# A change to a kernel

A Trainium2 kernel in raw Bass. Each change is traced through the code before it is run; then its result is given, and at the end why.

## The inputs

From the reference program:

~~~python
kernel_name = 'mk_xattn_seq_d4_seqx_r4_14c2b4'
~~~

The reference program's inputs, by name, type and shape:

~~~text
x: float32 [8, 256, 512]
ctx_2048: float32 [8, 256, 512]
mask_BxS2_ik0: int32 [8, 256]
L0_xattn_ln1_w: float32 [512]
L0_xattn_ln1_b: float32 [512]
L0_xattn_ln2_w: float32 [512]
L0_xattn_ln2_b: float32 [512]
L0_xattn_maa_x: float32 [512]
L0_xattn_maa_w1: float32 [512, 160]
L0_xattn_maa_w2: float32 [5, 32, 512]
L0_xattn_maa_stack: float32 [1, 5, 512]
L0_xattn_time_decay: float32 [512]
L0_xattn_td_w1: float32 [512, 64]
L0_xattn_td_w2: float32 [64, 512]
L0_xattn_u: float32 [32, 16, 1]
L0_xattn_Wr: float32 [512, 512]
L0_xattn_Wk: float32 [512, 512]
L0_xattn_Wv: float32 [512, 512]
L0_xattn_Wg: float32 [512, 512]
L0_xattn_Wo: float32 [512, 512]
L0_xattn_gn_w: float32 [512]
L0_xattn_gn_b: float32 [512]
L0_xattn_ffn_maa_k: float32 [512]
L0_xattn_ffn_maa_r: float32 [512]
L0_xattn_Wfk: float32 [512, 512]
L0_xattn_Wfr: float32 [512, 512]
L0_xattn_Wfv: float32 [512, 512]
L1_xattn_q_w: float32 [512, 512]
L1_xattn_q_b: float32 [512]
L1_xattn_kv_w: float32 [512, 1024]
L1_xattn_kv_b: float32 [1024]
L1_xattn_out_w: float32 [512, 512]
L1_xattn_out_b: float32 [512]
L1_xattn_postnorm_w: float32 [512]
L1_xattn_mlp_w1: float32 [512, 2048]
L1_xattn_mlp_b1: float32 [2048]
L1_xattn_mlp_w2: float32 [2048, 512]
L1_xattn_mlp_b2: float32 [512]
L2_xattn_ln1_w: float32 [512]
L2_xattn_ln1_b: float32 [512]
L2_xattn_ln2_w: float32 [512]
L2_xattn_ln2_b: float32 [512]
L2_xattn_maa_x: float32 [512]
L2_xattn_maa_w1: float32 [512, 160]
L2_xattn_maa_w2: float32 [5, 32, 512]
L2_xattn_maa_stack: float32 [5, 512]
L2_xattn_time_decay: float32 [512]
L2_xattn_decay_w1: float32 [512, 64]
L2_xattn_decay_w2: float32 [64, 512]
L2_xattn_faaaa: float32 [32, 16]
L2_xattn_Wr: float32 [512, 512]
L2_xattn_Wk: float32 [512, 512]
L2_xattn_Wv: float32 [512, 512]
L2_xattn_Wg: float32 [512, 512]
L2_xattn_Wo: float32 [512, 512]
L2_xattn_gn_w: float32 [512]
L2_xattn_gn_b: float32 [512]
L2_xattn_ffn_maa_k: float32 [512]
L2_xattn_ffn_maa_r: float32 [512]
L2_xattn_ffn_Wk: float32 [512, 512]
L2_xattn_ffn_Wr: float32 [512, 512]
L2_xattn_ffn_Wv: float32 [512, 512]
L3_xattn_w_q: float32 [512, 512]
L3_xattn_w_k: float32 [512, 512]
L3_xattn_w_v: float32 [512, 512]
L3_xattn_w_o: float32 [512, 512]
L3_xattn_alpha: float32 []
~~~

## The kernel

This version passes the check below. Parts that the changes do not touch are left out, as marked.

~~~python
import numpy as np
from contextlib import ExitStack
import concourse.bass as bass
from concourse import mybir
F32 = mybir.dt.float32
F32R = mybir.dt.float32r
I32 = mybir.dt.int32
ALU = mybir.AluOpType
ACT = mybir.ActivationFunctionType
AX = mybir.AxisListType.X
P = 128
E = 512
NC = E // P
B = 8
T = 256
TT = T // P
S = 16
HT = P // S
DM = 32
DD = 64
NG = 16
EPS = 1e-5
(LN1W, LN1B, MAAX, MAAK, MAAW, MAAV, MAAR, MAAG, DECAY, BONUS,
 GNW, GNB, LN2W, LN2B, FMK, FMR) = range(16)
NPAR = 16
(A_XK, C_OT, A_XW, A_PK, A_XR, A_PD1, C_GNT, A_XG, A_PD2, A_PR, C_WO, A_XV, A_PG, C_XT, A_PV,
 C_FR, A_CF, C_FK, F_XT, A_VT, C_FV, F_W1) = range(22)
NJ = 22
IN_C = (C_OT, C_GNT, C_WO, C_XT, C_FR, C_FK, C_FV)
IN_F = (F_XT, F_W1)
# ... lines 31 to 37 stand in the diff
    return n * per + k
def wait(eng, sem, value):
    if not (isinstance(value, int) and value <= 0):
        eng.wait_ge(sem, value)
def wait_apart(eng, s, sem, value):
    eng.wait_ge(sem, value)
    eng.nop().then_inc(s["parted"], 1)
def in_step(t, j):
    return 0 <= (t - 1 if j in IN_C else t + 2 if j in IN_F else t + 1) < B
class Step:
    def __init__(self, layer, t, u=None):
        tt = t if u is None else u * 2 + t
        self.first_t, self.t, self.parity = t, tt, t % 2
        self.wkv, self.behind = 0 <= t < B, in_step(t, C_OT)
        self.ahead, self.first = in_step(t, A_XK), in_step(t, F_XT)
        self.nb, self.nc = tt + B * layer, tt + (B * layer - 1)
        self.na, self.nf = tt + (B * layer + 1), tt + (B * layer + 2)
# ... lines 55 to 59 left out
    def job(self, j):
        return self.jobs + sum(in_step(self.first_t, i) for i in range(j + 1))
    def fills_before(self, j):
        return self.fills[j % 2] + sum(in_step(self.first_t, i) for i in range(j % 2, j, 2))
    def read(self, j):
        return self.fills_before(j) + 1
def pipeline(eng, layer, body):
    for t in (-2, -1, 0):
        body(Step(layer, t))
    with eng.Fori(0, 2) as u:
        body(Step(layer, 1, u))
# ... lines 71 to 78 stand in the diff
            return ctx.enter_context(nc.sbuf_tensor(tag + name, shape, dt))
        wr, wk, wv, wg, wo = (sb(n, [P, NC, E]) for n in ("wr", "wk", "wv", "wg", "wo"))
        wfk, wfr, wfv = (sb(n, [P, NC, E]) for n in ("wfk", "wfr", "wfv"))
        w1 = sb("w1", [P, NC, 5 * DM])
        w2 = sb("w2", [P, E])
        w2g = sb("w2g", [P, E])
        td1 = sb("td1", [P, NC, DD])
        td2 = sb("td2", [P, E])
        par = sb("par", [P, NPAR, NC])
# ... lines 88 to 100 stand in the diff
        c0, c1, xr = (sb(n, [P, 1024]) for n in ("c0", "c1", "xr"))
        ext2 = sb("ext2", [P, NC, T + 1])
        th = sb("th", [P, 4, T])
        thg = sb("thg", [P, T])
        td = sb("td", [P, T])
        small = sb("small", [P, 384])
        norms = {w: (small[:, o:o + 12].rearrange("p (a b) -> p a b", a=2),
                     small[:, o + 16:o + 20].rearrange("p (a b) -> p a b", a=2),
                     small[:, o + 24:o + 26], small[:, o + 28:o + 30]) for w, o in (("1", 0), ("2", 32))}
        hsum = small[:, 64:128]
        hvar = small[:, 128:192]
        hve = small[:, 192:256]
        hrs = small[:, 256:320]
        coef = small[:, 320:384]
        nhalf = k["nhalf"]
        def cm(x):
# ... lines 117 to 124 stand in the diff
        def step_end(eng, st):
            eng.nop().then_inc(s["step_done"], 1)
            wait_apart(eng, s, s["step_done"], up_to(st.steps, 5, 5))
        def job_of(st, j):
            return D[j % 2], dcm[j % 2]
        with nc.Block() as block:
            @block.sync
            def _(sp):
                def load(sem, *pairs):
                    for dst, name in pairs:
                        sp.dma_start(dst[:, :, :], w[name].rearrange("(c p) n -> p c n", p=P)).then_inc(s[sem], 16)
                sp.dma_start(par[:, :, :], w["par"]).then_inc(s["weights"], 16)
                load("weights", (w1, "w1"))
                def load_ahead():
                    sp.dma_start(w2[:, :], w["w2"][0:P, :]).then_inc(s["weights_a"], 16)
                    sp.wait_ge(s["zeros"], up_to(layer, 7, 2))
                    sp.dma_start(w2g[0:DM, :], w["w2"][P:P + DM, :]).then_inc(s["weights_a"], 16)
                    sp.dma_start(td2[0:DD, :], w["td2"]).then_inc(s["weights_a"], 16)
# ... lines 143 to 159 stand in the diff
                        sp.dma_start(xd[st.t - 1], tm(xr)).then_inc(s["x_stored"], 16)
                        sp.wait_ge(s["x_stored"], up_to(st.nc, 16, 16))
                    step_end(sp, st)
                pipeline(sp, layer, body)
            @block.tensor
            def _(pe):
                pe.wait_ge(s["weights"], up_to(layer, 16 * 2, 16 * 2))
                pe.wait_ge(s["zeros"], up_to(layer, 7, 7))
                def free(st, j):
                    wait(pe, s[f"free{j % 2}"], st.fills_before(j))
# ... lines 170 to 192 left out
                def dense(st, j):
# ... lines 194 to 203 left out
                    elif j == C_XT:
                        pe.wait_ge(s["normed2"], up_to(st.nc, 2, 2))
                        m = transposes_cm(dc, tm(c1))
                    elif j == C_FR:
                        pe.wait_ge(s["mix2"], up_to(st.nc, 8, 4))
                        m = product_tm(dt_, wfr, cm(c1))
                    elif j == C_FK:
                        pe.wait_ge(s["mix2"], up_to(st.nc, 8, 8))
                        m = product_cm(dc, wfk, cm(c1))
                    elif j == C_FV:
                        pe.wait_ge(s["kk"], up_to(st.nc, 1, 1))
# ... lines 215 to 218 left out
                    elif j == F_W1:
                        pe.wait_ge(s["mix0"], up_to(st.nf, 4, 4))
# ... lines 221 to 225 left out
                    elif j in MIXES:
                        f = MIXES[j][0]
                        pe.wait_ge(s["tanh1"], up_to(st.na, 5, 5))
# ... lines 229 to 232 left out
                    elif j in (A_PK, A_PV, A_PR, A_PG):
                        turn, wt = {A_PK: (0, wk), A_PR: (2, wr), A_PG: (3, wg), A_PV: (4, wv)}[j]
                        pe.wait_ge(s["mixed"], up_to(st.na, 5, turn + 1))
                        m = product_cm(dc, wt, cm((m0, m1)[turn % 2]))
                    elif j == A_PD1:
                        pe.wait_ge(s["mixed"], up_to(st.na, 5, 2))
                        for c in range(NC):
                            m = pe.matmul(dt_[0:DD, 0, 0:T], td1[:, c, :], cm(m1)[:, c, :], start=(c == 0), stop=(c == NC - 1))
                    elif j == A_PD2:
                        pe.wait_ge(s["tanh_d"], up_to(st.na, 1, 1))
                        for o in range(NC):
                            m = pe.matmul(dc[:, o, :], td2[:, o * P:(o + 1) * P], td[:, :], start=True, stop=True)
                    elif j == A_CF:
                        pe.wait_ge(s["ruk"], up_to(st.na, 4, 4))
                        for tt in range(TT):
                            for c in range(NC):
                                m = pe.matmul(dt_[:, 0, (tt * NC + c) * HT:(tt * NC + c + 1) * HT],
                                              cm(a0)[:, c, tt * P:(tt + 1) * P], head8[:, :], start=True, stop=True)
                    elif j == A_VT:
# ... lines 252 to 277 stand in the diff
                    if st.first_t == -1:
# ... lines 279 to 289 stand in the diff
                        if st.wkv and g >= 1:
                            reduce_heads(st, g - 1)
                    if st.wkv:
                        reduce_heads(st, NG - 1)
                        pe.wait_ge(s["reduced"], up_to(st.nb, NG, NG))
                    pe.wait_ge(s["dense"], st.job(NJ - 1))
                    step_end(pe, st)
                pipeline(pe, layer, body)
            @block.scalar
            def _(act):
                act.wait_ge(s["weights"], up_to(layer, 16 * 2, 16 * 2))
                act.wait_ge(s["zeros"], up_to(layer, 7, 7))
                def dense(st, j):
                    dt_, dc = job_of(st, j)
                    q = st.parity
                    def made():
                        act.wait_ge(s["dense"], st.job(j))
                    fr = s[f"free{j % 2}"]
# ... lines 308 to 311 left out
                    elif j == C_GNT:
# ... lines 313 to 316 left out
                        m.then_inc(fr, 1)
                    elif j in (C_XT, F_XT):
                        dst, lw, lb, row, batch = ((ext2, LN2W, LN2B, 0, st.t - 1) if j == C_XT
# ... lines 320 to 326 left out
                        m.then_inc(fr, 1)
                    elif j == C_FR:
                        made()
                        act.wait_ge(s["mix2"], up_to(st.nc, 8, 8))
                        act.activation(tm(c0), dt_[:, :, :], ACT.Tanh, scale=0.5).then_inc(fr, 1)
                    elif j == C_FK:
                        made()
                        act.activation(cm(c1), dc, ACT.Relu).then_inc(fr, 1)
                        act.wait_ge(fr, st.read(j))
                        act.activation(c1[:, :], c1[:, :], ACT.Square).then_inc(s["kk"], 1)
                    elif j == F_W1:
                        made()
                        for f in range(4):
                            act.activation(th[f * DM:(f + 1) * DM, f, :], dt_[f * DM:(f + 1) * DM, 0, 0:T],
                                           ACT.Tanh).then_inc(s["tanh1"], 1)
                        act.activation(thg[0:DM, :], dt_[0:DM, 0, T:2 * T], ACT.Tanh).then_inc(s["tanh1"], 1)
                        act.wait_ge(s["tanh1"], up_to(st.nf, 5, 5))
                        act.nop().then_inc(fr, 1)
                    elif j == A_PK:
                        made()
                        act.activation(kT[1 - q][:, :, :], dc, ACT.Copy).then_inc(fr, 1)
                    elif j == A_PR:
                        made()
                        act.activation(rT[1 - q][:, :, :], dc, ACT.Copy).then_inc(fr, 1)
                    elif j == A_PD1:
                        made()
                        act.activation(td[0:DD, :], dt_[0:DD, 0, 0:T], ACT.Tanh).then_inc(s["tanh_d"], 1)
                        act.wait_ge(s["tanh_d"], up_to(st.na, 1, 1))
                        act.nop().then_inc(fr, 1)
                    elif j == A_PD2:
                        made()
                        for c in range(NC):
                            m = act.activation(cm(a0)[:, c, :], dc[:, c, :], ACT.Exp, bias=par[:, DECAY, c:c + 1])
                        m.then_inc(fr, 1)
                        act.wait_ge(fr, st.read(j))
                        act.activation(decay[1 - q][:, :, 1:T + 1], cm(a0), ACT.Exp, scale=-1.0).then_inc(s["decay"], 1)
                    elif j == A_PV:
                        made()
# ... lines 365 to 371 stand in the diff
                        act.activation(cm(a0), dc, ACT.Tanh, scale=0.5).then_inc(s["g_tanh"], 1)
                def wkv(st, g):
                    c, jg = g // 4, g % 4
# ... lines 375 to 392 stand in the diff
                            wkv(st, g)
                            if g % 4 == 1 and g >= 4:
                                read_o(st, g // 4 - 1)
                        for j in SLOTS[g]:
                            if in_step(st.first_t, j):
                                dense(st, j)
                    if st.wkv:
                        read_o(st, NC - 1)
                        act.wait_ge(s["o_read"], up_to(st.nb, NC, NC))
# ... lines 402 to 408 stand in the diff
                pipeline(act, layer, body)
            @block.gpsimd
            def _(pool):
                pool.memset(w2g[:, :], 0.0).then_inc(s["zeros"], 1)
                pool.memset(td2[:, :], 0.0).then_inc(s["zeros"], 1)
                pool.memset(th[:, :, :], 0.0).then_inc(s["zeros"], 1)
                pool.memset(thg[:, :], 0.0).then_inc(s["zeros"], 1)
                pool.memset(td[:, :], 0.0).then_inc(s["zeros"], 1)
                pool.memset(decay[0][:, :, 0:1], 0.0).then_inc(s["zeros"], 1)
                pool.memset(decay[1][:, :, 0:1], 0.0).then_inc(s["zeros"], 1)
                def inverse_root(ssem, var, tmp, out, n, scale):
                    pool.tensor_scalar(tmp, var, scale, EPS, ALU.mult, ALU.add).then_inc(ssem, 1)
                    pool.wait_ge(ssem, up_to(n, 2, 1))
                    pool.tensor_tensor(out, tmp, nhalf[:, :], ALU.pow).then_inc(ssem, 1)
                def dense(st, j):
                    q = st.parity
                    if j == C_WO:
                        _, mv, vare, rstd = norms["2"]
                        wait_apart(pool, s, s["moments2"], up_to(st.nc, 2, 2))
                        inverse_root(s["rstd2"], mv[:, :, 1], vare, rstd, st.nc, 1.0)
                    elif j in MIXES:
                        turn = MIXES[j][1]
# ... lines 431 to 456 stand in the diff
                            inverse_root(s["rstd1"], mv[:, :, 1], vare, rstd, st.nf, 1.0)
                        for j in SLOTS[g]:
                            if in_step(st.first_t, j):
# ... lines 460 to 469 stand in the diff
                    if st.first:
                        pool.wait_ge(s["rstd1"], up_to(st.nf, 2, 2))
                    step_end(pool, st)
                pipeline(pool, layer, body)
            @block.vector
            def _(dve):
                dve.wait_ge(s["weights"], up_to(layer, 16 * 2, 16 * 2))
# ... lines 477 to 483 left out
                def normalise(x, out, n, which):
# ... lines 485 to 487 left out
                    for tt in range(TT):
                        dve.tensor_scalar(out[:, tt, :], x[:, tt, :], mv[:, tt, 0:1], rstd[:, tt:tt + 1],
                                          ALU.subtract, ALU.mult).then_inc(s["normed" + which], 1)
                def inverse_root(sem, n, x, half, y):
# ... lines 492 to 502 left out
                def shift(src, out, sem):
                    dve.tensor_tensor(cm(out), src[:, :, 0:T], src[:, :, 1:T + 1], ALU.subtract).then_inc(sem, 1)
                def mix(out, shifted, src, coef_row, sem):
                    for c in range(NC):
                        dve.scalar_tensor_tensor(out=cm(out)[:, c, :], in0=cm(shifted)[:, c, :],
                                                 scalar=par[:, coef_row, c:c + 1], in1=src[:, c, 1:T + 1],
                                                 op0=ALU.mult, op1=ALU.add).then_inc(sem, 1)
                def dense(st, j):
                    dt_, dc = job_of(st, j)
                    q = st.parity
                    def made():
                        dve.wait_ge(s["dense"], st.job(j))
                    def read(j):
                        dve.wait_ge(s[f"free{j % 2}"], st.read(j))
                    fr = s[f"free{j % 2}"]
                    if j == C_OT:
# ... lines 519 to 524 left out
                        m.then_inc(fr, 1)
# ... lines 526 to 533 left out
                    elif j == C_GNT:
                        read(j)
                        dve.scalar_tensor_tensor(out=cm(c0), in0=cm(c0), scalar=0.5, in1=gT[1 - q][:, :, :],
                                                 op0=ALU.mult, op1=ALU.mult).then_inc(s["gated"], 1)
                    elif j == C_WO:
                        made()
                        dve.wait_ge(s["x_residual"], up_to(st.nc, 16, 16))
                        dve.tensor_tensor(tm(xr), tm(xr), dt_[:, :, :], ALU.add).then_inc(fr, 1)
# ... lines 542 to 544 left out
                    elif j == C_XT:
                        read(j)
                        shift(ext2, c0, s["shifted2"])
                        dve.wait_ge(s["shifted2"], up_to(st.nc, 1, 1))
# ... lines 549 to 552 left out
                    elif j == C_FV:
                        made()
                        read(C_FR)
                        dve.scalar_tensor_tensor(out=tm(c0), in0=tm(c0), scalar=1.0, in1=dt_[:, :, :],
                                                 op0=ALU.add, op1=ALU.mult).then_inc(fr, 1)
                        read(j)
                        dve.scalar_tensor_tensor(out=xr[:, :], in0=c0[:, :], scalar=0.5, in1=xr[:, :],
                                                 op0=ALU.mult, op1=ALU.add).then_inc(s["x_new"], 1)
                    elif j == F_XT:
                        read(j)
                        shift(ext, sx, s["shifted1"])
                        dve.wait_ge(s["shifted1"], up_to(st.nf, 1, 1))
                        mix(m0, sx, ext, MAAX, s["mix0"])
                    elif j in MIXES:
                        f, turn, last = MIXES[j]
                        made()
                        if turn >= 2:
                            dve.wait_ge(s["dense"], st.job(last))
                        for c in range(NC):
                            m = dve.scalar_tensor_tensor(out=cm((m0, m1)[turn % 2])[:, c, :], in0=dc[:, c, :],
                                                         scalar=par[:, MAAK + f, c:c + 1], in1=cm(sx)[:, c, :],
                                                         op0=ALU.add, op1=ALU.mult).then_inc(s["shift_mixed"], 1)
                        dve.wait_ge(s["shift_mixed"], up_to(st.na, 20, 4 * turn + 4))
                        dve.nop().then_inc(fr, 1)
                    elif j == A_PG:
                        dve.wait_ge(s["g_tanh"], up_to(st.na, 1, 1))
                        dve.scalar_tensor_tensor(out=gT[1 - q][:, :, :], in0=cm(a0), scalar=1.0, in1=dc,
                                                 op0=ALU.add, op1=ALU.mult).then_inc(fr, 1)
                        read(j)
                        read(A_PR)
                        read(A_PK)
                        for c in range(NC):
                            dve.scalar_tensor_tensor(out=cm(a0)[:, c, :], in0=rT[1 - q][:, c, :],
                                                     scalar=par[:, BONUS, c:c + 1], in1=kT[1 - q][:, c, :],
                                                     op0=ALU.mult, op1=ALU.mult).then_inc(s["ruk"], 1)
                    elif j == A_CF:
                        made()
                        dve.tensor_copy(coef, dt_[:, 0, 0:TT * NC * HT]).then_inc(fr, 1)
# ... lines 591 to 623 stand in the diff
                            wkv(st, g)
                        if st.behind and g == 1:
                            dve.wait_ge(s["squared"], up_to(st.nc, 1, 1))
                            dve.tensor_reduce(hvar, oP[:, :, :].rearrange("p c (h j) -> p (c h) j", j=S), AX, ALU.add)\
                               .then_inc(s["hvar"], 1)
                            dve.wait_ge(s["hvar"], up_to(st.nc, 1, 1))
                            dve.tensor_scalar(hve, hvar, 1.0 / S, EPS, ALU.mult, ALU.add).then_inc(s["hve"], 1)
                            dve.wait_ge(s["hve"], up_to(st.nc, 1, 1))
                            inverse_root(s["hrs"], st.nc, hve, hvar, hrs)
                        if st.first and C_FK in SLOTS[g]:
                            dve.wait_ge(s["x_loaded"], up_to(st.nf, 16, 16))
                            moments(tm(a0), st.nf, "1")
                        for j in SLOTS[g]:
                            if in_step(st.first_t, j):
                                dense(st, j)
                        if st.first and F_XT in SLOTS[(g + 1) % NG]:
                            if st.ahead:
# ... lines 641 to 647 stand in the diff
                        dve.wait_ge(s["mix0"], up_to(st.nf, 4, 4))
                    if st.behind:
# ... lines 650 to 660 stand in the diff
KT = KEYS // P
F = 2048
NF = F // P
RMS_EPS = 1e-6
MASKED = -3e38
QB, KB, VB, PW, B1 = 0, NC, 2 * NC, 3 * NC, 4 * NC
L_Q, L_KX, L_VX, L_P = 0, 1, 2, 3
# ... lines 668 to 677 left out
    before = sum(i % 2 in buffers for i in L_NEXT) if not isinstance(n, int) or n >= 0 else 0
# ... lines 679 to 681 left out
def latent_layer(nc, k, s, w, ctx_dram, mask, x_src, x_dst):
    ident, nhalf = k["ident"], k["nhalf"]
    with ExitStack() as ctx:
        def sb(name, shape, dt=F32):
            return ctx.enter_context(nc.sbuf_tensor("l_" + name, shape, dt))
# ... lines 687 to 700 left out
        kT = sb("kT", [P, NC, KEYS])
        v = sb("v", [P, KT, E])
        probs = [[sb(f"probs{i}{j}", [P, KEYS]) for j in range(TT)] for i in range(2)]
        ring = sb("ring", [P, 8, KT, T])
# ... lines 705 to 711 left out
        D, V, O = k["D"], k["V"], k["O"]
# ... lines 713 to 721 left out
        xs = x_src.rearrange("b (s p) e -> b p s e", p=P)
# ... lines 723 to 735 left out
        with nc.Block() as block:
            @block.sync
            def _(sp):
# ... lines 739 to 750 left out
                def batch(n):
# ... lines 752 to 769 left out
            def _(pe):
                pe.wait_ge(s["l_weights"], 16 * 6)
                pe.wait_ge(s["l_zeros"], 2)
                def batch(n):
                    def free(j):
# ... lines 775 to 903 left out
            def _(act):
                act.wait_ge(s["l_weights"], 16 * 6)
                def batch(n):
# ... lines 907 to 986 left out
            def _(pool):
# ... lines 988 to 990 left out
                def batch(n, first):
# ... lines 992 to 1012 left out
            def _(dve):
                dve.wait_ge(s["l_weights"], 16 * 6)
                dve.wait_ge(s["l_zeros"], 2)
                def batch(n):
# ... lines 1017 to 1086 left out
        self.n, self.parity = (n if u is None else u * 2 + n), n % 2
# ... lines 1088 to 1101 left out
def cross_layer(nc, k, s, w, ctx_dram, x_src, out):
    ident = k["ident"]
    scale = float(E) ** -0.5
    with ExitStack() as ctx:
        def sb(name, shape, dt=F32):
            return ctx.enter_context(nc.sbuf_tensor("x_" + name, shape, dt))
# ... lines 1108 to 1114 left out
        cT, xT, kT = pair("cT", [P, NC, T]), pair("xT", [P, NC, T]), pair("kT", [P, NC, T])
# ... lines 1116 to 1120 left out
        D, S_, PT_ = k["D"], k["V"], k["O"]
        dcm = [d[:, :, :].rearrange("p b (c t) -> p (b c) t", t=T) for d in D]
        cs = ctx_dram.rearrange("b (s p) e -> b p s e", p=P)
        xs = x_src.rearrange("b (s p) e -> b p s e", p=P)
# ... lines 1125 to 1135 left out
        with nc.Block() as block:
            @block.sync
            def _(sp):
# ... lines 1139 to 1142 left out
                def batch(b):
# ... lines 1144 to 1157 left out
            def _(pe):
# ... lines 1159 to 1171 left out
                def batch(b):
                    def free(j):
# ... lines 1174 to 1233 left out
            def _(act):
                for i, dst in enumerate((wkq, wvo)):
                    for half in range(2):
                        act.wait_ge(s["x_dense"], 2 * i + half + 1)
                        act.activation(dst[:, 2 * half:2 * half + 2, :], D[half][:, :, :], ACT.Copy)\
                           .then_inc(s[f"x_free{half}"], 1)
                def batch(b):
                    def copy(j, dst):
                        i = b.buffer(j)
                        act.wait_ge(s["x_dense"], b.made(j))
                        act.activation(dst[:, :, :], dcm[i], ACT.Copy).then_inc(s[f"x_free{i}"], 1)
# ... lines 1245 to 1251 left out
                    if b.this:
                        act.wait_ge(s["x_dense"], b.made(X_PT))
                        for kt in range(TT):
                            act.activation(pT[:, kt, :], PT_[kt][:, 0:T], ACT.Copy).then_inc(s["x_pt_read"], 1)
# ... lines 1256 to 1261 left out
            def _(dve):
                dve.wait_ge(s["x_weights_v"], 16 * 3)
                def batch(b):
                    def made(j):
                        dve.wait_ge(s["x_dense"], b.made(j))
                    if b.this:
# ... lines 1268 to 1271 left out
                        dve.tensor_scalar(neg, top, -scale, None, ALU.mult).then_inc(s["x_neg"], 1)
                    if b.more:
                        made(X_CT)
                        dve.tensor_copy(cT[1 - b.parity][:, :, :], dcm[0]).then_inc(s["x_free0"], 1)
                    if b.this:
# ... lines 1277 to 1279 left out
                        dve.tensor_scalar(gain, inv, alpha[:, 0:1], None, ALU.mult).then_inc(s["x_gain"], 1)
# ... lines 1281 to 1283 left out
                        for tt in range(TT):
                            dve.scalar_tensor_tensor(out=y[b.parity][:, tt, :], in0=D[1][:, tt, :],
                                                     scalar=gain[:, tt:tt + 1], in1=xtok[b.parity][:, tt, :],
                                                     op0=ALU.mult, op1=ALU.add).then_inc(s["x_y"], 1)
                        dve.wait_ge(s["x_y"], up_to(b.n, TT, TT))
                        dve.nop().then_inc(s["x_free1"], 1)
                    if b.more:
                        made(X_V)
                        dve.tensor_copy(v[1 - b.parity][:, :, :], D[0][:, :, :]).then_inc(s["x_free0"], 1)
# ... lines 1293 to 1302 stand in the diff
CROSS_SEMS = """x_batch_done x_weights x_weights_v x_ctx x_x x_dense x_free0 x_free1 x_exp x_pt_read x_top x_neg
x_inv x_gain x_y x_out""".split()
def four_layers(nc, t, out):
    scratch = [nc.dram_tensor(f"x_after_{i}", [B, T, E], F32, kind="Internal").ap() for i in range(3)]
# ... lines 1307 to 1356 stand in the diff
    }
    for i, pre, names in ((0, "L0_xattn_", ("td_w1", "td_w2", "u", "Wfk", "Wfr", "Wfv")),
                          (1, "L2_xattn_", ("decay_w1", "decay_w2", "faaaa", "ffn_Wk", "ffn_Wr", "ffn_Wv"))):
        td1, td2, u, fk, fr, fv = (a[pre + n] for n in names)
        g = lambda n: a[pre + n]
        stack = g("maa_stack").reshape(5, E)
# ... lines 1363 to 1369 stand in the diff
    kvw, kvb = g("kv_w").reshape(E, E, 2), g("kv_b").reshape(E, 2)
    t |= {"l_wq": g("q_w"), "l_wk": kvw[:, :, 0], "l_wv": kvw[:, :, 1], "l_wo": g("out_w"), "l_w1": g("mlp_w1"),
          "l_w2": g("mlp_w2"),
          "l_par": np.concatenate([cols(v) for v in (g("q_b"), kvb[:, 0], kvb[:, 1], g("postnorm_w"), g("mlp_b1"))], axis=1),
          "l_expand": (np.arange(NH)[:, None] == np.arange(E)[None, :] // DH).astype(np.float32),
          "l_out_b": g("out_b").reshape(1, E), "l_b2": g("mlp_b2").reshape(1, E)}
    g = lambda n: a["L3_xattn_" + n]
    t |= {"x_wq": g("w_q"), "x_wk": g("w_k"), "x_wv": g("w_v"), "x_wo": g("w_o").T, "x_alpha": g("alpha").reshape(1, 1)}
    return {n: np.ascontiguousarray(x) for n, x in t.items()}
# ... lines 1379 to 1389 left out
~~~

## The check

Each version is built for the chip and then run in the instruction-level simulator with its race detector on. The run must end, and the outputs must be finite and agree with the reference within bounds. A version can fail by a data race, a semaphore race, a deadlock, NaN or inf, wrong values, a read of memory that it has not written, or a refusal by the build. The simulator fills memory that was never written with NaN and refuses most reads of bytes that still belong to an earlier tile.

## Change 1, to the kernel above

~~~diff
--- before.py
+++ after.py
@@ -31,7 +31,8 @@
 MIXES = {A_XK: (0, 0, F_XT), A_XW: (1, 1, F_W1), A_XR: (3, 2, A_PK), A_XG: (4, 3, A_PD1), A_XV: (2, 4, A_PR)}
 SLOTS = [[A_XK, C_OT], [A_XW, A_PK], [A_XR, A_PD1], [C_GNT, A_XG], [A_PD2, A_PR], [C_WO], [A_XV, A_PG],
          [C_XT], [A_PV], [C_FR], [A_CF], [C_FK], [F_XT, A_VT], [C_FV], [F_W1], []]
-ON_POOL = (0, 1, 3, 5, 6, 7, 9, 11, 12, 13, 14)
+RING = 8
+LEAD = 4
 NEWTON = 3
 ROOT_STEPS = 2 + 3 * NEWTON
 def up_to(n, per, k):
@@ -71,8 +72,8 @@
         body(Step(layer, 2, u))
     for t in (5, 6, 7, 8):
         body(Step(layer, t))
-def rwkv_layer(nc, layer, k, sems, w, x_src, x_dst):
-    ident, stT, s0, selr, red, head8 = k["ident"], k["stT"], k["s0"], k["selr"], k["red"], k["head8"]
+def rwkv_layer(nc, layer, k, sems, w, x_src, x_dst, v_rows):
+    ident, stT, s0, red, head8 = k["ident"], k["stT"], k["s0"], k["red"], k["head8"]
     tag = f"r{layer}_"
     with ExitStack() as ctx:
         def sb(name, shape, dt=F32):
@@ -88,13 +89,10 @@
         decay = [sb(f"decay{i}", [P, NC, T + 1]) for i in range(2)]
         kT = [sb(f"kT{i}", [P, NC, T]) for i in range(2)]
         rT = [sb(f"rT{i}", [P, NC, T]) for i in range(2)]
-        vhi = [sb(f"vhi{i}", [P, NC, T], F32R) for i in range(2)]
-        vlo = [sb(f"vlo{i}", [P, NC, T], F32R) for i in range(2)]
         gT = [sb(f"gT{i}", [P, NC, T]) for i in range(2)]
         uv = [sb(f"uv{i}", [P, TT, E]) for i in range(2)]
         oP = sb("oP", [P, NC, T])
-        wrep = sb("wrep", [P, 4, T])
-        drive = sb("drive", [P, 4, T])
+        ring = [sb(f"ring{i}", [P, 4, T]) for i in range(RING)]
         state = [sb(f"state{i}", [P, 4, T]) for i in range(2)]
         a0, sx, m0, m1 = (sb(n, [P, 1024]) for n in ("a0", "sx", "m0", "m1"))
         ext = sb("ext", [P, NC, T + 1])
@@ -117,8 +115,9 @@
             return x[:, :].rearrange("p (c t) -> p c t", c=NC)
         def tm(x):
             return x[:, :].rearrange("p (s e) -> p s e", s=TT)
-        D, V, O = k["D"], k["V"], k["O"]
+        D, O = k["D"], k["O"][0]
         dcm = [d[:, :, :].rearrange("p b (c t) -> p (b c) t", t=T) for d in D]
+        wrep, r_now = k["VV"], k["O"][1]
         s = sems
         xs = x_src.rearrange("b (s p) e -> b p s e", p=P)
         xd = x_dst.rearrange("b (s p) e -> b p s e", p=P)
@@ -143,17 +142,37 @@
                     load("weights_a", (td1, "td1"), (wk, "Wk"), (wr, "Wr"), (wg, "Wg"), (wv, "Wv"))
                 def load_behind():
                     load("weights_c", (wo, "Wo"), (wfr, "Wfr"), (wfk, "Wfk"), (wfv, "Wfv"))
+                def store_v(st):
+                    sp.wait_ge(s["v"], up_to(st.na, 1, 1))
+                    sp.dma_start(v_rows[1 - st.parity].rearrange("(c p) t -> p c t", p=P)[:, :, 1:T],
+                                 cm(m1)[:, :, 0:T - 1]).then_inc(s["v_stored"], 16)
+                    sp.wait_ge(s["v_stored"], up_to(st.na, 16, 16))
+                def load_v(parity, g):
+                    c, jg = g // 4, g % 4
+                    rows = v_rows[parity][c * P + 4 * jg:c * P + 4 * jg + 1, :]
+                    spread = bass.AP(rows.tensor, rows.offset, [[S * T, HT], [0, S], [1, 4 * T]])
+                    sp.dma_start(ring[g % RING][:, :, :].rearrange("p j t -> p (j t)"), spread).then_inc(s[f"v_ring{g % RING}"], 16)
                 def body(st):
                     if st.first_t == -1:
                         load_behind()
                     if st.behind:
                         sp.dma_start(tm(xr), xs[st.t - 1]).then_inc(s["x_residual"], 16)
+                    for g in range(NG):
+                        if g == NG - RING and st.ahead:
+                            store_v(st)
+                        if st.wkv:
+                            sp.wait_ge(s["scanned"], up_to(st.nb, NG, g + 1))
+                        if st.wkv and g + RING < NG:
+                            load_v(st.parity, g + RING)
+                        if st.ahead and g + RING >= NG:
+                            load_v(1 - st.parity, g + RING - NG)
+                        if st.first and g == 10:
+                            if st.ahead:
+                                wait_apart(sp, s, s["dense"], st.job(A_CF))
+                            sp.dma_start(tm(a0), xs[st.t + 2]).then_inc(s["x_loaded"], 16)
+                            if st.first_t == -2:
+                                load_ahead()
                     if st.first:
-                        if st.ahead:
-                            wait_apart(sp, s, s["dense"], st.job(A_CF))
-                        sp.dma_start(tm(a0), xs[st.t + 2]).then_inc(s["x_loaded"], 16)
-                        if st.first_t == -2:
-                            load_ahead()
                         wait_apart(sp, s, s["x_loaded"], up_to(st.nf, 16, 16))
                     if st.behind:
                         wait_apart(sp, s, s["x_new"], up_to(st.nc, 1, 1))
@@ -252,26 +271,13 @@
                         pe.wait_ge(s["v"], up_to(st.na, 1, 1))
                         m = transposes_tm(dt_, cm(m1))
                     m.then_inc(s["dense"], 1)
-                def spread_v(st, g):
-                    c, jg = g // 4, g % 4
-                    for half in range(2):
-                        n = 2 * g + half
-                        if n >= 2:
-                            pe.wait_ge(s["kv"], up_to(st.nb, 2 * NG, n - 1))
-                        for i in range(2):
-                            j = 4 * (2 * half + i) + jg
-                            for part in (vhi, vlo):
-                                m = pe.matmul(V[half][:, i * T:(i + 1) * T], selr[:, j, :], part[st.parity][:, c, :],
-                                              start=(part is vhi), stop=(part is vlo))
-                        m.then_inc(s["spread"], 1)
                 def reduce_heads(st, g):
                     c, jg = g // 4, g % 4
-                    if jg == 0 and c >= 2:
-                        pe.wait_ge(s["o_read"], up_to(st.nb, NC, c - 1))
-                    pe.wait_ge(s["rs"] if g not in ON_POOL else s["rs_pool"],
-                               rs_value(st, g))
+                    if jg == 0 and c >= 1:
+                        pe.wait_ge(s["o_read"], up_to(st.nb, NC, c))
+                    pe.wait_ge(s["rs"], up_to(st.nb, NG, g + 1))
                     for q in range(4):
-                        m = pe.matmul(O[c % 2][32 * q:32 * q + 32, 0:T], red[:, jg, :], state[g % 2][:, q, :],
+                        m = pe.matmul(O[32 * q:32 * q + 32, 0:T], red[:, jg, :], state[g % 2][:, q, :],
                                       start=(jg == 0), stop=(jg == 3))
                     m.then_inc(s["reduced"], 1)
                 def body(st):
@@ -279,11 +285,7 @@
                         pe.wait_ge(s["weights_a"], up_to(layer, 16 * 8, 16 * 8))
                     if st.first_t == 1:
                         pe.wait_ge(s["weights_c"], up_to(layer, 16 * 4, 16 * 4))
-                    if st.wkv:
-                        spread_v(st, 0)
                     for g in range(NG):
-                        if st.wkv and g >= 1:
-                            spread_v(st, g)
                         for j in SLOTS[g]:
                             if in_step(st.first_t, j):
                                 dense(st, j)
@@ -365,7 +367,6 @@
                         act.activation(cm(m1), dc, ACT.Copy).then_inc(s["v"], 1)
                         act.wait_ge(s["v"], up_to(st.na, 1, 1))
                         act.nop().then_inc(fr, 1)
-                        act.activation(vhi[1 - q][:, :, :], cm(m1), ACT.Copy).then_inc(s["v_high"], 1)
                     elif j == A_PG:
                         made()
                         act.wait_ge(s["decay"], up_to(st.na, 1, 1))
@@ -375,18 +376,17 @@
                     if jg == 0:
                         if c >= 1:
                             act.wait_ge(s["scanned"], up_to(st.nb, NG, 4 * c))
-                        act.activation(wrep[:, :, :], decay[st.parity][:, c:c + 1, 0:T].broadcast_to([P, 4, T]),
+                        act.activation(wrep[:, :].rearrange("p (j t) -> p j t", t=T),
+                                       decay[st.parity][:, c:c + 1, 0:T].broadcast_to([P, 4, T]),
                                        ACT.Copy).then_inc(s["wrep"], 1)
-                    if g >= 1:
-                        act.wait_ge(s["scanned"], up_to(st.nb, NG, g))
-                    act.activation(drive[:, :, 0:1],
-                                   s0[:, bass.ds(st.t, 1), c, jg:S:4].rearrange("p a j -> p j a"),
-                                   ACT.Copy).then_inc(s["s0_in"], 1)
+                        if c >= 1:
+                            act.wait_ge(s["rs"], up_to(st.nb, NG, 4 * c))
+                        act.activation(r_now[:, 0:T], rT[st.parity][:, c, :], ACT.Copy).then_inc(s["r_now"], 1)
                 def read_o(st, c):
                     act.wait_ge(s["reduced"], up_to(st.nb, NG, 4 * c + 4))
                     if st.behind and c == 0:
                         act.wait_ge(s["hvar"], up_to(st.nc, 1, 1))
-                    act.activation(oP[:, c, :], O[c % 2][:, 0:T], ACT.Copy).then_inc(s["o_read"], 1)
+                    act.activation(oP[:, c, :], O[:, 0:T], ACT.Copy).then_inc(s["o_read"], 1)
                 def body(st):
                     for g in range(NG):
                         if st.wkv:
@@ -402,7 +402,7 @@
                     if st.first:
                         act.wait_ge(s["tanh1"], up_to(st.nf, 5, 5))
                     if st.ahead:
-                        act.wait_ge(s["v_high"], up_to(st.na, 1, 1))
+                        act.wait_ge(s["v"], up_to(st.na, 1, 1))
                     if st.behind:
                         act.wait_ge(s["kk"], up_to(st.nc, 1, 1))
                     step_end(act, st)
@@ -431,26 +431,30 @@
                         pool.wait_ge(s["shift_mixed"], up_to(st.na, 20, 4 * turn + 4))
                         m = cm((m0, m1)[turn % 2])
                         pool.tensor_tensor(m, m, ext[:, :, 1:T + 1], ALU.add).then_inc(s["mixed"], 1)
-                    elif j == A_PV:
-                        pool.wait_ge(s["v_high"], up_to(st.na, 1, 1))
-                        pool.tensor_tensor(vlo[1 - q][:, :, :], cm(m1), vhi[1 - q][:, :, :].bitcast(F32),
-                                           ALU.subtract).then_inc(s["v_low"], 1)
                 def scale_heads(st):
                     pool.wait_ge(s["hrs"], up_to(st.nc, ROOT_STEPS, ROOT_STEPS))
                     v = c1[:, :].rearrange("p (h j) -> p h j", j=S)
                     pool.tensor_tensor(v, v, hrs.unsqueeze(2).broadcast_to([P, TT * NC * HT, S]),
                                        ALU.mult).then_inc(s["gn_scaled"], 1)
-                def wkv(st, g):
-                    if g in ON_POOL:
-                        c = g // 4
-                        pool.wait_ge(s["scanned"], up_to(st.nb, NG, g + 1))
-                        pool.tensor_tensor(state[g % 2][:, :, :], state[g % 2][:, :, :],
-                                           rT[st.parity][:, c:c + 1, :].broadcast_to([P, 4, T]),
-                                           ALU.mult).then_inc(s["rs_pool"], 1)
+                def drive(batch, n, parity, g):
+                    c, jg = g // 4, g % 4
+                    kv = ring[g % RING]
+                    pool.wait_ge(s[f"v_ring{g % RING}"], up_to(n, 16 * (NG // RING), 16 * (g // RING + 1)))
+                    pool.tensor_copy(kv[:, :, 0:1], s0[:, bass.ds(batch, 1), c, jg:S:4].rearrange("p a j -> p j a"))\
+                        .then_inc(s["s0_in"], 1)
+                    pool.tensor_tensor(kv[:, :, 1:T], kv[:, :, 1:T],
+                                       kT[parity][:, c:c + 1, 0:T - 1].broadcast_to([P, 4, T - 1]),
+                                       ALU.mult).then_inc(s["kv"], 1)
+                def drive_ahead(st, g):
+                    if g + LEAD < NG:
+                        if st.wkv:
+                            drive(st.t, st.nb, st.parity, g + LEAD)
+                    elif st.ahead:
+                        pool.wait_ge(s[f"free{A_PK % 2}"], st.read(A_PK))
+                        drive(st.t + 1, st.na, 1 - st.parity, g + LEAD - NG)
                 def body(st):
                     for g in range(NG):
-                        if st.wkv:
-                            wkv(st, g)
+                        drive_ahead(st, g)
                         if st.first and C_FK in SLOTS[g]:
                             _, mv, vare, rstd = norms["1"]
                             wait_apart(pool, s, s["moments1"], up_to(st.nf, 2, 2))
@@ -460,10 +464,8 @@
                                 dense(st, j)
                         if st.behind and g == 1:
                             scale_heads(st)
-                    if st.wkv:
-                        pool.wait_ge(s["rs_pool"], up_to(st.nb, len(ON_POOL), len(ON_POOL)))
                     if st.ahead:
-                        pool.wait_ge(s["v_low"], up_to(st.na, 1, 1))
+                        pool.wait_ge(s["kv"], up_to(st.na, NG, LEAD))
                         pool.wait_ge(s["mixed"], up_to(st.na, 5, 5))
                     if st.behind:
                         pool.wait_ge(s["rstd2"], up_to(st.nc, 2, 2))
@@ -591,33 +593,25 @@
                     elif j == A_VT:
                         made()
                         read(A_CF)
-                        dve.tensor_tensor(uv[1 - q][:, :, :].rearrange("p s (h j) -> p (s h) j", j=S),
-                                          dt_[:, :, :].rearrange("p s (h j) -> p (s h) j", j=S),
-                                          coef.unsqueeze(2).broadcast_to([P, TT * NC * HT, S]), ALU.mult).then_inc(fr, 1)
+                        dve.tensor_tensor(uv[1 - q][:, :, :].rearrange("p s (h b a) -> p (s h) b a", b=4, a=4),
+                                          dt_[:, :, :].rearrange("p s (h a b) -> p (s h) b a", b=4, a=4),
+                                          coef.unsqueeze(2).unsqueeze(3).broadcast_to([P, TT * NC * HT, 4, 4]),
+                                          ALU.mult).then_inc(fr, 1)
                 def wkv(st, g):
                     c = g // 4
-                    k_ = kT[st.parity][:, c:c + 1, 0:T - 1].broadcast_to([P, 2, T - 1])
-                    if g >= 1:
-                        dve.wait_ge(s["scanned"], up_to(st.nb, NG, g))
-                    for half in range(2):
-                        dve.wait_ge(s["spread"], up_to(st.nb, 2 * NG, 2 * g + half + 1))
-                        dve.tensor_tensor(drive[:, 2 * half:2 * half + 2, 1:T],
-                                          V[half][:, :].rearrange("p (i t) -> p i t", i=2)[:, :, 0:T - 1], k_,
-                                          ALU.mult).then_inc(s["kv"], 1)
-                    dve.wait_ge(s["kv"], up_to(st.nb, 2 * NG, 2 * g + 2))
+                    dve.wait_ge(s["kv"], up_to(st.nb, NG, g + 1))
                     dve.wait_ge(s["s0_in"], up_to(st.nb, NG, g + 1))
                     dve.wait_ge(s["wrep"], up_to(st.nb, NC, c + 1))
                     if g >= 2:
                         dve.wait_ge(s["reduced"], up_to(st.nb, NG, g - 1))
-                    dve.tensor_tensor_scan(state[g % 2][:, :, :].rearrange("p j t -> p (j t)"),
-                                           wrep[:, :, :].rearrange("p j t -> p (j t)"),
-                                           drive[:, :, :].rearrange("p j t -> p (j t)"),
+                    dve.tensor_tensor_scan(state[g % 2][:, :, :].rearrange("p j t -> p (j t)"), wrep[:, :],
+                                           ring[g % RING][:, :, :].rearrange("p j t -> p (j t)"),
                                            0.0, ALU.mult, ALU.add).then_inc(s["scanned"], 1)
-                    if g not in ON_POOL:
-                        dve.wait_ge(s["scanned"], up_to(st.nb, NG, g + 1))
-                        dve.tensor_tensor(state[g % 2][:, :, :], state[g % 2][:, :, :],
-                                          rT[st.parity][:, c:c + 1, :].broadcast_to([P, 4, T]),
-                                          ALU.mult).then_inc(s["rs"], 1)
+                    dve.wait_ge(s["scanned"], up_to(st.nb, NG, g + 1))
+                    dve.wait_ge(s["r_now"], up_to(st.nb, NC, c + 1))
+                    dve.tensor_tensor(state[g % 2][:, :, :], state[g % 2][:, :, :],
+                                      r_now[:, 0:T].unsqueeze(1).broadcast_to([P, 4, T]),
+                                      ALU.mult).then_inc(s["rs"], 1)
                 def body(st):
                     for g in range(NG):
                         if st.wkv:
@@ -641,7 +635,7 @@
                                 dve.wait_ge(s["dense"], st.job(A_PV))
                             normalise(tm(a0), tm(m0), st.nf, "1")
                     if st.wkv:
-                        dve.wait_ge(s["rs"], rs_value(st, NG - 1))
+                        dve.wait_ge(s["rs"], up_to(st.nb, NG, NG))
                     if st.ahead:
                         dve.wait_ge(s[f"free{A_VT % 2}"], st.read(A_VT))
                     if st.first:
@@ -650,11 +644,6 @@
                         dve.wait_ge(s["x_new"], up_to(st.nc, 1, 1))
                     step_end(dve, st)
                 pipeline(dve, layer, body)
-def rs_value(st, g):
-    if g in ON_POOL:
-        return up_to(st.nb, len(ON_POOL), ON_POOL.index(g) + 1)
-    mine = [i for i in range(NG) if i not in ON_POOL]
-    return up_to(st.nb, len(mine), mine.index(g) + 1)
 NH = 16
 DH = 32
 KEYS = 2 * T
@@ -1293,10 +1282,10 @@
                     if b.this:
                         batch_end(dve, b)
                 batches(dve, batch)
-RWKV_SEMS = """weights weights_a weights_c zeros step_done dense free0 free1 spread kv s0_in wrep scanned rs rs_pool reduced o_read
+RWKV_SEMS = """weights weights_a weights_c zeros step_done dense free0 free1 kv s0_in wrep r_now scanned rs reduced o_read
+v_stored v_ring0 v_ring1 v_ring2 v_ring3 v_ring4 v_ring5 v_ring6 v_ring7
 x_residual x_new x_stored x_loaded centred squared hsum hvar hve hrs gn_scaled gated stats1 moments1 rstd1 normed1
-stats2 moments2 rstd2 normed2 shifted1 shifted2 mix0 mix2 kk tanh1 shift_mixed mixed tanh_d decay v v_high
-v_low g_tanh ruk""".split()
+stats2 moments2 rstd2 normed2 shifted1 shifted2 mix0 mix2 kk tanh1 shift_mixed mixed tanh_d decay v g_tanh ruk""".split()
 LATENT_SEMS = """l_batch_done l_weights l_late_weights l_xb l_xnew l_zeros l_ctx l_x l_mask l_bias l_dense l_free0 l_free1 l_scores l_masked
 l_neg l_exp l_values l_o_read l_inv l_scaled l_attended l_residual l_squares l_biased l_rstd l_normed l_new
 l_stored""".split()
@@ -1307,50 +1296,47 @@
     with ExitStack() as ctx:
         def sb(name, shape, dt=F32):
             return ctx.enter_context(nc.sbuf_tensor(name, shape, dt))
-        s = {n: ctx.enter_context(nc.semaphore("s_" + n)) for n in ["constants", "rounded", "parted"] + RWKV_SEMS + LATENT_SEMS + CROSS_SEMS}
+        s = {n: ctx.enter_context(nc.semaphore("s_" + n)) for n in ["constants", "halves", "parted"] + RWKV_SEMS + LATENT_SEMS + CROSS_SEMS}
         k = dict(
             ident=sb("ident", [P, P]), stT=sb("stT", [P, B, 2, NC]), s0=sb("s0", [P, B, NC, S]),
-            selr=sb("selr", [P, S, P], F32R), red=sb("red", [P, 4, 32]), head8=sb("head8", [P, HT]),
+            red=sb("red", [P, 4, 32]), head8=sb("head8", [P, HT]),
             nhalf=sb("nhalf", [P, TT]),
             D=[ctx.enter_context(nc.psum_tensor(f"D{i}", [P, 2, 512], F32)) for i in range(2)],
-            V=[ctx.enter_context(nc.psum_tensor(f"V{i}", [P, 512], F32)) for i in range(2)],
+            VV=ctx.enter_context(nc.psum_tensor("V", [P, 1024], F32)),
             O=[ctx.enter_context(nc.psum_tensor(f"O{i}", [P, 512], F32)) for i in range(2)],
         )
-        with nc.sbuf_tensor("sel", [P, S, P], F32) as sel, nc.Block() as block:
+        k["V"] = [k["VV"][:, 512 * i:512 * i + 512] for i in range(2)]
+        with nc.Block() as block:
             @block.sync
             def _(sp):
-                for dst, name in ((k["ident"], "c_ident"), (sel, "c_sel"), (k["red"], "c_red"), (k["head8"], "c_head8"),
+                for dst, name in ((k["ident"], "c_ident"), (k["red"], "c_red"), (k["head8"], "c_head8"),
                                   (k["stT"], "state_rows"), (k["s0"], "state_heads")):
                     sp.dma_start(dst[tuple([slice(None)] * len(dst.shape))], t[name]).then_inc(s["constants"], 16)
-                sp.wait_ge(s["constants"], 16 * 6)
+                sp.wait_ge(s["constants"], 16 * 5)
             @block.vector
             def _(dve):
-                dve.memset(k["nhalf"][:, :], -0.5).then_inc(s["rounded"], 1)
-                dve.wait_ge(s["constants"], 16 * 6)
-                dve.tensor_copy(k["selr"][:, :, :], sel[:, :, :]).then_inc(s["rounded"], 1)
-                dve.wait_ge(s["rounded"], 2)
+                dve.memset(k["nhalf"][:, :], -0.5).then_inc(s["halves"], 1)
+                dve.wait_ge(s["halves"], 1)
         def rw(i):
             return {n: t[f"r{i}_{n}"] for n in ("w1", "w2", "td1", "td2", "Wk", "Wv", "Wr", "Wg", "Wo", "Wfr", "Wfk", "Wfv", "par")}
-        rwkv_layer(nc, 0, k, s, rw(0), t["x"], scratch[0])
+        v_rows = nc.dram_tensor("v_rows", [2, E, T], F32, kind="Internal").ap()
+        rwkv_layer(nc, 0, k, s, rw(0), t["x"], scratch[0], v_rows)
         latent_layer(nc, k, s, {n: t["l_" + n] for n in ("wq", "wk", "wv", "wo", "w1", "w2", "par", "expand", "out_b", "b2")},
                      t["ctx"], t["mask"], scratch[0], scratch[1])
-        rwkv_layer(nc, 1, k, s, rw(1), scratch[1], scratch[2])
+        rwkv_layer(nc, 1, k, s, rw(1), scratch[1], scratch[2], v_rows)
         cross_layer(nc, k, s, {n: t["x_" + n] for n in ("wq", "wk", "wv", "wo", "alpha")}, t["ctx"], scratch[2], out)
 def laid_out(inputs):
     a = {n: np.asarray(x) for n, x in inputs.items()}
     cols = lambda v: v.reshape(-1, P).T
     head = np.arange(P) // S
-    row = np.arange(P) % S
-    sel = np.zeros((P, S, P), np.float32)
-    for j in range(S):
-        sel[:, j, :] = (head[:, None] == head[None, :]) & (row[:, None] == j)
     red = np.zeros((P, 4, 32), np.float32)
     for jg in range(4):
         red[np.arange(P), jg, HT * jg + head] = 1.0
+    by_group = np.arange(E).reshape(E // S, 4, 4).transpose(0, 2, 1).reshape(E)
     ctx = a["ctx_2048"]
     t = {
         "x": a["x"], "ctx": ctx, "mask": a["mask_BxS2_ik0"].reshape(B, 1, T),
-        "c_ident": np.eye(P, dtype=np.float32), "c_sel": sel, "c_red": red,
+        "c_ident": np.eye(P, dtype=np.float32), "c_red": red,
         "c_head8": (head[:, None] == np.arange(HT)[None, :]).astype(np.float32),
         "state_rows": ctx[:, 0:2].reshape(B, 2, NC, P).transpose(3, 0, 1, 2),
         "state_heads": ctx[:, 2:2 + S].reshape(B, NC, P, S).transpose(2, 0, 1, 3),
@@ -1363,7 +1349,7 @@
         vectors = [g("ln1_w"), g("ln1_b"), g("maa_x"), *stack, g("time_decay"), u.reshape(E), g("gn_w"), g("gn_b"),
                    g("ln2_w"), g("ln2_b"), g("ffn_maa_k"), g("ffn_maa_r")]
         t |= {f"r{i}_w1": g("maa_w1"), f"r{i}_w2": g("maa_w2").reshape(5 * DM, E), f"r{i}_td1": td1, f"r{i}_td2": td2,
-              f"r{i}_Wk": g("Wk").T, f"r{i}_Wv": g("Wv").T, f"r{i}_Wr": g("Wr").T, f"r{i}_Wg": g("Wg").T,
+              f"r{i}_Wk": g("Wk").T, f"r{i}_Wv": g("Wv").T[:, by_group], f"r{i}_Wr": g("Wr").T, f"r{i}_Wg": g("Wg").T,
               f"r{i}_Wo": g("Wo").T, f"r{i}_Wfr": fr.T, f"r{i}_Wfk": fk.T, f"r{i}_Wfv": fv.T,
               f"r{i}_par": np.stack([cols(v) for v in vectors], axis=1)}
     g = lambda n: a["L1_xattn_" + n]
~~~

### Trace

1. Hunks in the diff's order.
- Constants: `ON_POOL` goes; `RING = 8` and `LEAD = 4` arrive.
- Signature: `v_rows` added, `selr` dropped.
- SBUF: `vhi`, `vlo`, `wrep`, `drive` go; eight `ring` tensors [P,4,T] arrive.
- PSUM: `O` becomes `O[0]`, `wrep` is `k["VV"]` (two banks), `r_now` is `O[1]`.
- Sync: `store_v` and `load_v` move v through DRAM; the x load moves to g == 10. Semaphores `v_stored`, `v_ring0..7`.
- Tensor: `spread_v` goes; `reduce_heads` uses one bank and `rs` only.
- Scalar: `vhi` copy goes; `wrep` and `r_now` are written to PSUM; the step ends on `v`.
- GpSimd: products with r go; `drive` multiplies ring rows by k, four groups ahead.
- Vector: `uv` is permuted; the scan reads PSUM and ring; all products with r are here.
- Setup: `sel` and `selr` go, five constants remain, `v_rows` [2,E,T] is created, and `Wv` columns are permuted.

2. Space and banks. Removed per partition: four 4096-byte v tensors, `wrep` and `drive` at 4096 each, and `selr` at 8192, 32768 bytes in all. Added: 8 × 4096 = 32768. SBUF is level. PSUM is D 4 banks, VV 2, O 2, exactly 8.

3. Operand legality. The scan takes `wrep` from PSUM and the ring from SBUF. The product takes `state` from SBUF and `r_now` from PSUM. The Trainium skill (PSUM) permits one PSUM tensor input per VectorE instruction, and 4-byte writes by ScalarE. GpSimd's `drive` touches only `ring`, `s0` and `kT`, all SBUF. The `uv` product has free dimensions 64, 4, 4, which is three.

4. Is the permutation right? `by_group` puts old channel 16h+4a+b at 16h+4b+a. Thus `c * P + 4 * jg` begins four rows holding j = jg, jg+4, jg+8, jg+12. The seed slice `jg:S:4` has the same order. For `uv`, input offset 4a+b holds old channel 4b+a and lands at output offset 4b+a. The order is restored, so wrong values do not come from here.

5. Ring semaphores, batch n. Group 0 waits `v_ring0` at 32n+16 and group 8 at 32n+32, from `16 * (g // RING + 1)`. Groups 0..7 load at g = 8..15 of the previous step, and groups 8..15 at g = 0..7 of their own. For ring 0, sync waits `scanned` 16n+1 before loading group 8. That scan waited for `kv` and `s0_in`, and that `kv` waited for the earlier DMA. Two loads on one ring semaphore are never in flight together, and the overwrite follows the last reader.

6. Is `kv` monotonic? Slots 0..11 drive groups 4..15 of batch n, and slots 12..15 drive groups 0..3 of batch n+1. Counts run 16n+5..16n+16, then 16n+17..16n+20. The end wait `up_to(st.na, NG, LEAD)` is 16(n+1)+4, which matches. `kT` is complete before slot 12 by `free{A_PK % 2}`. Column 0 and columns 1:T are disjoint writes, and the scan waits for both.

7. Can the pipeline deadlock? `store_v` waits for A_PV of slot 8, then `scanned` 9 permits load 0; GpSimd needs that at slot 12. At g = 10 sync waits for A_CF, also slot 10, and Vector needs `x_loaded` only at slot 11, after its scan. In step -1 there are no `scanned` waits, and all eight loads follow `store_v`. No cycle appears there.
The single output bank is tighter. PE slot 5 runs `reduce_heads(4)` and waits `o_read` 1; Scalar issues it at the start of slot 5 after `reduced` 4, given by PE slot 4. Vector's group 6 needs `reduced` 5. Groups 8 and 12 repeat this at PE slots 9 and 13, before Vector's groups 10 and 14. The printed waits resolve forward.

8. PSUM reuse. Scalar rewrites `wrep` after `scanned` 4c and `r_now` after `rs` 4c; Vector's next scan waits `wrep` c+1 and its product waits `r_now` c+1. For c = 0 the previous step ends after `rs` reaches NG. PE uses `O[0]` only, and `o_read` precedes each new start. No same-bank overlap follows. The in-place product waits for `scanned`, so Vector's read after its own write is ordered.

9. `m1` and DRAM ordering. Sync reads `m1` after `v` and waits `v_stored` before leaving g = 8. The next mix writes of `m1` are in the next step. Loads from `v_rows` are issued only after `up_to(st.na, 16, 16)`. Reusing a parity two steps later follows all sixteen scans of the earlier batch. No DRAM race appears.

10. Who writes every byte that `load_v` reads? The store is `[:, :, 1:T]` from `cm(m1)[:, :, 0:T - 1]`: columns 1..255 of each row. The tensor is created with `kind="Internal"`, and no printed line writes column 0. The load takes `[[S * T, HT], [0, S], [1, 4 * T]]`: 1024 contiguous elements per source run, covering offsets 0, 256, 512 and 768. Those four are column 0 of four rows.
First trip: step -1, g = 8, `load_v(0, 0)` reads offsets 0, 256, 512, 768 of `v_rows[0]`, never written. A middle trip, parity 1 and g = 6, starts at row 136 and again includes column 0 of rows 136..139. The last group has the same gap.

11. Does the gap reach the arithmetic? `pool.tensor_copy(kv[:, :, 0:1], ...)` replaces ring column 0 after the load, and the product covers only `1:T`. The scan therefore sees s0, and results stay finite and correct if the copy is allowed to carry the fill. The DMA itself still reads unwritten DRAM bytes, and the stated check counts a read of memory the version has not written as a failure. Whether its test looks at a pure copy is the remaining uncertainty; the Trainium skill does not say.

12. Setup. Five constant DMAs match `16 * 5`. The `V` halves of `VV` keep the shape [P,512]. `v_rows` in layer 1 follows the layer 0 block; counters use `B * layer`.

13. Weighing. Arithmetic, counts, bank use and ordering hold. The one fault is the unwritten column 0 of `v_rows`, read by the first ring load on every schedule, before any scan. It is harmless to values because the seed copy overwrites it, which leaves a considerable chance of passing. The forecast is a refused read of never-written memory at the first `load_v`.

Verdict before the run: it reads memory that it has not written, or goes out of bounds (chance of passing: 46 in 100).

### Result

The version produced NaN or inf.

~~~text
NonfiniteError: v_rows has 512 nan elements, 0.390625%
~~~

## Trying a fix

Step 10 found it. One `load_v` source reads HT × S × 4T = 8 × 16 × 1024 = 131072 elements of `v_rows`. Column 0 supplies 8 × 16 × 4 = 512 NaN, which is 0.390625%. Storing whole rows and shifting by one on the load removes the gap.

~~~diff
--- before.py
+++ after.py
@@ -145,12 +145,13 @@
                 def store_v(st):
                     sp.wait_ge(s["v"], up_to(st.na, 1, 1))
-                    sp.dma_start(v_rows[1 - st.parity].rearrange("(c p) t -> p c t", p=P)[:, :, 1:T],
-                                 cm(m1)[:, :, 0:T - 1]).then_inc(s["v_stored"], 16)
+                    sp.dma_start(v_rows[1 - st.parity].rearrange("(c p) t -> p c t", p=P),
+                                 cm(m1)).then_inc(s["v_stored"], 16)
                     sp.wait_ge(s["v_stored"], up_to(st.na, 16, 16))
                 def load_v(parity, g):
                     c, jg = g // 4, g % 4
                     rows = v_rows[parity][c * P + 4 * jg:c * P + 4 * jg + 1, :]
-                    spread = bass.AP(rows.tensor, rows.offset, [[S * T, HT], [0, S], [1, 4 * T]])
-                    sp.dma_start(ring[g % RING][:, :, :].rearrange("p j t -> p (j t)"), spread).then_inc(s[f"v_ring{g % RING}"], 16)
+                    spread = bass.AP(rows.tensor, rows.offset, [[S * T, HT], [0, S], [1, 4 * T - 1]])
+                    sp.dma_start(ring[g % RING][:, :, :].rearrange("p j t -> p (j t)")[:, 1:4 * T], spread)\
+                        .then_inc(s[f"v_ring{g % RING}"], 16)
                 def body(st):
                     if st.first_t == -1:
~~~

The store now writes all 256 columns, and each load reads 1023 stored elements into ring positions 1 to 1023. Position t of each row still receives v at t - 1. The seed copy writes all four column zeros, including the one the load skips, and the scan waits for `s0_in`. Semaphore counts and space are unchanged. The new risks are the odd run of 1023 in the DMA, and a later ordering or value fault that the early stop hid. Chance of passing: 80 in 100.

The patched version passed the check.

The pass confirms that whole-row stores and the shifted load remove the gap; the patched version was not run on a chip. The patch cures the fault and adds no wait. Both parities share these two DMAs, so no second place needs mending, and the changes to the store and to the load were tested only together.

## Why change 1 failed

The rule comes from the stated check: memory never written holds NaN, and the run showed that a DMA carrying it into the ring fails even though those elements are replaced later.

Before the change these lines were safe because v stayed on chip. `spread_v` wrote all T columns of each `V[half][:, i * T:(i + 1) * T]`, the product read only `[:, :, 0:T - 1]` of them, and column 0 of `drive` was written from `s0` and never loaded.

In the failing version `pool.tensor_copy(kv[:, :, 0:1], ...)` replaces ring column 0, and the product with k covers only `1:T`. By the kernel code, leftover DRAM bytes would not reach a result on a chip, so for this fault only the checker objects.

The trace in hindsight. The missing bytes were foreseen, but the predicted form of failure was not. Step 10 decided it, and it holds. Step 13 is false in "a refused read of never-written memory": the run reported `NonfiniteError`. Step 10 spelled out only the first run's four offsets; the load has 8 distinct runs, each repeated 16 times. The result settles the doubt in step 11 whether a pure copy is examined, since the seed copy did not save the failing version. The patched version still relies on that seed copy for all four column zeros of the ring, and it passed.

To carry over. When a change routes data through a new DRAM scratch tensor, compare the columns stored with every element the load's access pattern spans. The simulator's NaN fill can fail the run at the load even if a later copy overwrites those elements.
